# A change to a kernel

A Trainium2 kernel in raw Bass. Each change is traced through the code before it is run; then its result is given, and at the end why.

## The inputs

From the reference program:

~~~python
kernel_name = 'mk_adj_preln_d4_adj_r2_31f38f'
~~~

The reference program's inputs, by name, type and shape:

~~~text
x: float32 [8, 1024, 64]
adj: float32 [1024, 1024]
L0_gnn_H: float32 [1024, 64]
L0_gnn_W: float32 [64, 64]
L0_gnn_W_ind: float32 [64, 64]
L0_gnn_a_node: float32 [64]
L0_gnn_a_gn: float32 [64]
L0_gnn_a_ge: float32 [64]
L0_gnn_fcW: float32 [64, 128]
L0_gnn_fcb: float32 [128]
L0_gnn_av: float32 [128]
L1_gnn_intervention_value: float32 [1, 64]
L1_gnn_W1: float32 [64, 128]
L1_gnn_b1: float32 [64]
L1_gnn_W2: float32 [64, 64]
L1_gnn_b2: float32 [64]
L2_gnn_Wh: float32 [8, 64, 128]
L2_gnn_bh: float32 [8, 128]
L2_gnn_W_out: float32 [1024, 64]
L2_gnn_b_out: float32 [64]
L3_gnn_W: float32 [64, 64]
~~~

## The kernel

This version passes the check below. Parts that the changes do not touch are left out, as marked.

~~~python
from contextlib import ExitStack
import concourse.bass as bass
from concourse import mybir
B, N, F = 8, 1024, 64
E = 64
P = 128
T = N // P
BF = B * F
BP = B // 2
HEADS, HID = 8, 128
HP = HEADS // 2
HALF = 512
EPS = 1e-5
NEG_EDGE = -1e9
NEG_GAT = -1e16
# ... lines 16 to 25 left out
X = mybir.AxisListType.X
class Steps:
    def __init__(self, eng, sem):
        self.eng, self.sem, self.base, self.n = eng, sem, 0, 0
# ... lines 30 to 33 left out
    def wait(self, back=0):
        self.eng.wait_ge(self.sem, self.base + (self.n - back))
def hyper_gat_stack(nc, x, adj, H, W, W_ind, a_node, a_gn, a_ge, fcW, fcb, av, iv, W1, b1, W2, b2,
                    Wh, bh, W_out, b_out, W3, out):
    life = ExitStack()
    with life:
        def sb(name, shape, dt=fp32, scope=life):
            return scope.enter_context(nc.sbuf_tensor(name, shape, dt))
        in_use = []
        def sem(name):
            in_use.append(nc.alloc_semaphore(name=name))
            return in_use[-1]
# ... lines 46 to 49 left out
        ps = life.enter_context(nc.psum_tensor("ps", [P, 8, HALF], fp32))
        bank = [ps[:, i, :] for i in range(8)]
        xs = sb("xs", [P, T, BF])
        hn = sb("hn", [P, T, BF])
# ... lines 54 to 57 left out
        ident = sb("ident", [P, P])
# ... lines 59 to 62 left out
        flags = sb("flags", [1, 2], i32)
# ... lines 64 to 69 left out
        bout_row = sb("bout_row", [P, F])
# ... lines 71 to 98 left out
                def _(eng):
                    eng.wait_ge(mean_done, 1)
                    nc.scalar.activation(scratch[:, :, :], dst[:, :, :], ACT.Square).then_inc(sq_done, 1)
                    eng.wait_ge(v_done, 4 if adds is not None else 3)
                    nc.scalar.activation(ln_std[:, :], ln_sum[:, :], ACT.Sqrt, bias=eps_col[:, :], scale=1.0 / F)\
                        .then_inc(std_done, 1)
# ... lines 105 to 108 left out
                def _(eng):
                    for i, (_, srcs) in enumerate(groups):
                        if i >= 4:
                            eng.wait_ge(emptied[i % 2], (i - 4) // 2 + 1)
                        for j, s in enumerate(srcs):
                            mm = nc.tensor.transpose(bank[i % 4][:, j * P:(j + 1) * P], s, ident[:, :])
                        mm.then_inc(filled, 1)
                @block.vector
                def _(eng):
                    for i in range(0, len(groups), 2):
                        eng.wait_ge(filled, i + 1)
                        nc.vector.tensor_copy(groups[i][0], bank[i % 4][:, :]).then_inc(emptied[0], 1)
                    eng.wait_ge(emptied[0], (len(groups) + 1) // 2)
                @block.scalar
                def _(eng):
                    for i in range(1, len(groups), 2):
                        eng.wait_ge(filled, i + 1)
                        nc.scalar.activation(groups[i][0], bank[i % 4][:, :], ACT.Copy).then_inc(emptied[1], 1)
                    eng.wait_ge(emptied[1], len(groups) // 2)
# ... lines 128 to 132 left out
        adjN = sb("adjN", [P, T, N], scope=l0)
# ... lines 134 to 216 left out
            def _(eng):
                for j in range(4):
                    mm = nc.tensor.transpose(bank[0][:, j * P:(j + 1) * P], raw[:, j, :], ident[:, :])
                mm.then_inc(p_tr, 1)
# ... lines 221 to 242 left out
            def _(eng):
                eng.wait_ge(nb_v, 1)
                nc.scalar.activation(adjR[:, :, :], adjT[:, :, :], ACT.Copy).then_inc(nb_s, 1)
# ... lines 246 to 305 left out
            def _(eng):
                for i in range(T * BP):
                    t, bp = divmod(i, BP)
                    eng.wait_ge(proj_done, i + 1)
                    nc.vector.tensor_copy(hWi[:, t, bp * P:(bp + 1) * P], bank[i % 4][:, 130:258]).then_inc(proj_v, 1)
                eng.wait_ge(proj_v, T * BP)
# ... lines 312 to 421 left out
            def _(eng):
                for bp in range(BP):
                    eng.wait_ge(a_v, 3 * bp + 1)
                    nc.gpsimd.tensor_tensor(LG[:, bp, :], LG[:, bp, :], MT[:, :], ALU.mult).then_inc(a_pool, 1)
# ... lines 426 to 460 left out
            def _(eng):
                nc.scalar.activation(exg[:, :], aggx[:, :], ACT.Exp).then_inc(e_exp, 1)
                eng.wait_ge(e_z, 1)
                for h in range(2):
                    nc.scalar.activation(th[:, h, :, :].rearrange("k b e -> k (b e)"), bank[[1, 4][h]][:, 0:BP * E],
                                         ACT.Tanh, bias=fcb_col[:, :]).then_inc(e_th, 1)
# ... lines 467 to 524 left out
            def _(eng):
                nc.vector.memset(acc[:, :, :], 0.0).then_inc(i_v, 1)
                nc.vector.memset(zacc[:, :, :], 0.0).then_inc(i_v, 1)
                nc.vector.memset(kc[:, :], 0.0).then_inc(i_v, 1)
                eng.wait_ge(i_v, 3)
        def slots_stage(name, count, guarded):
# ... lines 531 to 534 left out
            def body(fn):
                def run(eng):
# ... lines 537 to 539 left out
                    if guarded:
                        need = eng.value_load(flags[0:1, 0:1], min_val=0, max_val=E)
# ... lines 542 to 546 left out
            with nc.Block() as block:
# ... lines 548 to 604 left out
                def vector(eng, i):
                    OWN = 6
# ... lines 607 to 668 left out
            def _(eng):
                nc.vector.memset(neg_one[:, :], -1.0).then_inc(n1, 1)
                eng.wait_ge(n1, 1)
# ... lines 672 to 678 left out
            def _(eng):
                for nt in range(T):
                    for mt in range(T):
                        mm = nc.tensor.matmul(bank[nt][:, :], adjT[:, mt, nt * P:(nt + 1) * P], hWi[:, mt, :],
                                              start=mt == 0, stop=mt == T - 1)
                    mm.then_inc(i_done, 1)
            @block.scalar
            def _(eng):
                for nt in range(T):
                    eng.wait_ge(i_done, nt + 1)
                    nc.scalar.activation(ind[:, nt, :], bank[nt][:, :], ACT.Copy, scale=deg[:, nt:nt + 1])\
                        .then_inc(i_read, 1)
                eng.wait_ge(i_read, T)
# ... lines 692 to 708 left out
        for kind, src in enumerate((ind, acc)):
            transpose_stage(f"pair{kind}_t", natural_to_transposed(src, hT))
            z_d, th_d, sc_d, sc_c = (sem(f"pair{kind}_{s}") for s in ("z", "tanh", "score", "copied"))
            with nc.Block() as block:
                @block.tensor
                def _(eng):
                    def scores(i):
# ... lines 716 to 734 left out
                def _(eng):
                    for i in range(BP * 4):
                        eng.wait_ge(z_d, i + 1)
                        if i >= 2:
                            eng.wait_ge(sc_d, i - 1)
                        nc.scalar.activation(thp[:, i % 2, :], bank[i % 2][:, :], ACT.Tanh, bias=fcb_col[:, :])\
                            .then_inc(th_d, 1)
                @block.vector
                def _(eng):
                    eng.wait_ge(sc_d, BP * 4)
                    nc.vector.tensor_copy(scp[:, kind, :, :].rearrange("p t b -> p (t b)"),
                                          bank[4][:, 0:T * B]).then_inc(sc_c, 1)
                    eng.wait_ge(sc_c, 1)
# ... lines 748 to 767 left out
            def _(eng):
                eng.wait_ge(f_v, 1)
                nc.scalar.activation(dif[:, :, :], dif[:, :, :], ACT.Exp).then_inc(f_s, 1)
# ... lines 771 to 780 left out
            def _(eng):
                for b in range(B):
                    eng.dma_start(hn[0:1, 0, b * F:(b + 1) * F], iv).then_inc(iv_in, 16)
                eng.wait_ge(iv_in, 16 * B)
# ... lines 785 to 789 left out
        with nc.Block() as block:
# ... lines 791 to 840 left out
            def _(eng):
                with eng.Fori(0, MAX_STEPS) as step:
# ... lines 843 to 847 left out
                    for g in range(G):
                        bp, h = divmod(g, 2)
                        eng.wait_ge(h_d, step * G + g + 1)
                        nc.scalar.activation(hidT[:, bp, h * HALF:(h + 1) * HALF], bank[2 + g % 2][:, :], ACT.Relu,
                                             bias=b1_col[:, :]).then_inc(h_c, 1)
                    for g in range(G):
                        bp, h = divmod(g, 2)
                        eng.wait_ge(v_d, step * G + g + 1)
                        nc.scalar.activation(hT[:, bp, h * HALF:(h + 1) * HALF], bank[4 + g % 2][:, :], ACT.Identity,
                                             bias=b2_col[:, :]).then_inc(v_c, 1)
# ... lines 858 to 873 left out
        r2 = sb("r2", [P, T, BF], scope=l2)
# ... lines 875 to 877 left out
            def _(eng):
                nc.vector.tensor_tensor(xs[:, :, :], xs[:, :, :], hn[:, :, :], ALU.add).then_inc(add_done, 1)
                eng.wait_ge(add_done, 1)
# ... lines 881 to 890 left out
            def _(eng):
                for h in range(2):
                    eng.dma_start(Wh_s[h * F:(h + 1) * F, :, :], Wh.rearrange("h f d -> f h d")).then_inc(w_in, 16)
                eng.dma_start(Wo_s[:, :, :], W_out.rearrange("(h d) o -> d h o", d=HID)).then_inc(w_in, 16)
                for h in range(HEADS):
                    eng.dma_start(bh_s[:, h:h + 1], bh[h, :].unsqueeze(1)).then_inc(w_in, 16)
                eng.wait_ge(w_in, 16 * (3 + HEADS))
# ... lines 898 to 909 left out
            def _(eng):
                eng.wait_ge(w_t, 1)
                nc.vector.tensor_copy(WT[:, :, :].rearrange("d h f -> d (h f)"), bank[0][:, :]).then_inc(w_tc, 1)
                eng.wait_ge(g_d, 1)
                nc.vector.tensor_copy(GG[:, :, :].rearrange("f a c -> f (a c)"), bank[1][0:F, :]).then_inc(g_c, 1)
                eng.wait_ge(g_c, 1)
        lo = sb("lo", [P, 1], scope=l2)
# ... lines 917 to 924 left out
        RA, RB, RC = in_xs[:, 0], in_xs[:, 1], in_hn[:, 1]
# ... lines 926 to 940 left out
        low = sb("low", [P, 1], scope=l2a)
        tick = sb("tick", [P, 1], scope=l2a)
# ... lines 943 to 947 left out
        saved = nc.dram_tensor("saved", (2, P, T, BF), fp32).ap()
# ... lines 949 to 951 left out
            def _(eng):
                for j, a in enumerate((xs, hn)):
                    eng.dma_start(saved[j], a[:, :, :]).then_inc(c_out, 16)
                eng.wait_ge(c_out, 32)
# ... lines 956 to 967 left out
            def _(eng):
                nc.scalar.activation(xsp[0][:, :, :], hn[:, :, :], ACT.Copy).then_inc(c_s, 1)
                nc.scalar.activation(adjB[:, :, :], adjT[:, :, :], ACT.Copy).then_inc(c_s2, 1)
                eng.wait_ge(c_s2, 1)
                eng.wait_ge(c_p, 1)
                nc.scalar.activation(xsp[1][:, :, :], r2[:, :, :], ACT.Copy).then_inc(c_s, 1)
# ... lines 974 to 999 left out
        with nc.Block() as block:
            @block.tensor
            def _(eng):
# ... lines 1003 to 1057 left out
                def scores(t, j):
# ... lines 1059 to 1078 left out
                def values(t, k):
# ... lines 1080 to 1154 left out
            def _(eng):
                def gathered(t, bp):
                    eng.wait_ge(f["gathered"], t * 3 * BP + 3 * bp + 1)
                    for a in range(2):
                        src = G_bank[3 * bp % 4][a * F:(a + 1) * F, :]
# ... lines 1160 to 1162 left out
                        ins = nc.scalar.activation(RC[0:F, b, :], src, ACT.Copy)
                    ins.then_inc(f["ga"], 1)
                def adj_out(t):
                    eng.wait_ge(f["adj"], t + 1)
                    eng.wait_ge(f["u"], t * J)
                    nc.scalar.activation(adjc[:, :], bank[2], ACT.Copy).then_inc(f["adj_out"], 1)
# ... lines 1169 to 1173 left out
                def queries_2(t, b):
                    eng.wait_ge(f["yr"], t * B + b + 1)
                    eng.wait_ge(f["y3"], t * B + b)
                    nc.scalar.activation(Y2[:, :], YR[:, :], ACT.Copy).then_inc(f["y2"], 1)
                def transposed(t, k):
                    eng.wait_ge(f["tr"], t * J + k + 1)
                    if k >= 2:
                        eng.wait_ge(f["o"], t * J + k - 1)
                    nc.scalar.activation(PTc[:, k % 2, :], bank[3 + k % 2], ACT.Copy).then_inc(f["tr_out"], 1)
                def heads_transposed(t, w):
                    eng.wait_ge(f["ot"], t * B + w + 1)
                    nc.scalar.activation(oTc[:, :], bank[6], ACT.Copy).then_inc(f["ot_out"], 1)
                def heads_joined(t, w):
                    eng.wait_ge(f["h2"], t * B + w + 1)
                    nc.scalar.activation(r2[:, t, w * F:(w + 1) * F], bank[6][:, 0:F], ACT.Copy)\
                        .then_inc(f["h2_out"], 1)
                def steps(t):
                    for j in range(J):
# ... lines 1192 to 1201 left out
                        nc.scalar.activation(Pc[:, j % 2, :], Uc[:, j % 2, :], ACT.Exp,
                                             bias=nmc[:, j % 2:j % 2 + 1]).then_inc(f["p"], 1)
# ... lines 1204 to 1245 left out
            def _(eng):
                def choice(t, mt):
                    if mt == 0:
                        eng.wait_ge(f["adj"], t)
                    nc.vector.tensor_scalar(Sel[:, mt, :], iota1[:, :], pos[:, mt, column_of(t)], None,
                                            ALU.is_equal).then_inc(f["sel"], 1)
# ... lines 1252 to 1256 left out
                def gathered(t, bp, j):
                    k = 3 * bp + j
                    eng.wait_ge(f["gathered"], t * 3 * BP + k + 1)
                    for a in range(2):
                        src = G_bank[k % 4][a * F:(a + 1) * F, :]
                        b = 2 * bp + a
                        if j == 1:
                            nc.vector.tensor_copy(RB[0:F, b, :], src)
                            ins = nc.vector.tensor_copy(RB[F:P, b, :], src)
                        else:
                            ins = nc.vector.tensor_copy(RC[F:P, b, :], src)
                    ins.then_inc(f["gv"], 1)
                def rows_out(t):
                    for w in range(BP):
                        eng.wait_ge(f["v"], t * BP + w + 1)
                        nc.vector.tensor_copy(Vc[:, 2 * w:2 * w + 2, :, 0:F].rearrange("p b c f -> p (b c) f"),
                                              bank[[5, 6, 7, 5][w]].rearrange("p (g f) -> p g f", f=F))\
                            .then_inc(f["v_out"], 1)
# ... lines 1275 to 1286 left out
                def inverse(t, k):
                    eng.wait_ge(f["o"], t * J + k + 1)
                    if k >= 2:
                        eng.wait_ge(f["norm"], t * J + k - 1)
                    nc.vector.reciprocal(rzc[:, k % 2:k % 2 + 1], O_bank[k % 2][:, F:F + 1]).then_inc(f["rz"], 1)
                def normalised(t, k):
                    eng.wait_ge(f["rz"], t * J + k + 1)
# ... lines 1294 to 1296 left out
                    nc.vector.tensor_scalar(ob[:, w % 2, h * F:(h + 1) * F], O_bank[k % 2][:, 0:F],
                                            rzc[:, k % 2:k % 2 + 1], None, ALU.mult).then_inc(f["norm"], 1)
                def masked(t, j):
# ... lines 1300 to 1304 left out
                    else:
                        eng.wait_ge(f["p"], t * J)
                        eng.wait_ge(f["lo"], t)
# ... lines 1308 to 1311 left out
                    nc.vector.tensor_tensor_reduce(Uc[:, j % 2, :], bank[j % 2], adjc[:, :], 1.0, -3.0e38,
                                                   ALU.mult, ALU.max, mst[:, j:j + 1]).then_inc(f["own"], 1)
                    eng.wait_ge(f["own"], t * J + j + 1)
                    nc.vector.tensor_scalar(nmc[:, j % 2:j % 2 + 1], mst[:, j:j + 1], -1.0, None, ALU.mult)\
                        .then_inc(f["u"], 1)
                def heads_biased(t, w):
                    eng.wait_ge(f["cat"], t * B + w + 1)
                    eng.wait_ge(f["h2"], t * B + w)
                    nc.vector.tensor_tensor(catc[:, :, :], ps[:, 6:8, :].rearrange("p a (c n) -> p (a c) n", n=P),
                                            bh_aq[:, :].unsqueeze(2).to_broadcast([P, HEADS, P]), ALU.add)\
                        .then_inc(f["bias"], 1)
                def heads_leaky(t, w):
                    eng.wait_ge(f["bias"], t * B + w + 1)
                    nc.vector.scalar_tensor_tensor(catc[:, :, :], catc[:, :, :], 0.01, catc[:, :, :],
                                                   ALU.mult, ALU.max).then_inc(f["leaky"], 1)
# ... lines 1327 to 1343 left out
                def tail(t, more):
# ... lines 1345 to 1350 left out
                    nc.vector.tensor_reduce(low[:, :], mst[:, :], X, ALU.min, negate=True).then_inc(f["tmin"], 1)
                    eng.wait_ge(f["tmin"], t + 1)
                    nc.vector.tensor_tensor(lo[:, :], lo[:, :], low[:, :], ALU.max).then_inc(f["lo"], 1)
# ... lines 1354 to 1381 left out
        l2b = ExitStack()
        adjN = sb("adjN2", [P, T, N], scope=l2b)
        xb = sb("xb", [P, T, 2, F], scope=l2b)
        V = sb("V", [P, T, F + 1], scope=l2b)
        kT = sb("kT", [P, N], scope=l2b)
        yT = sb("yT", [P, N], scope=l2b)
        G_s = sb("G_s", [F, P], scope=l2b)
        Wh_p = sb("Wh_p", [P, HID], scope=l2b)
        Wo_p = sb("Wo_p", [P, 2, F], scope=l2b)
        bh_p = sb("bh_p", [P, 2], scope=l2b)
        U = sb("U", [P, 2, N], scope=l2b)
        Pr = sb("Pr", [P, 2, N], scope=l2b)
        PT = sb("PT", [P, 2, N], scope=l2b)
        nm = sb("nm", [P, 2], scope=l2b)
        rz = sb("rz", [P, 2], scope=l2b)
        oh = sb("oh", [P, T, P], scope=l2b)
# ... lines 1398 to 1429 stand in the diff
                def scores(i):
                    eng.wait_ge(q["u"], g0 + i)
                    for h in range(2):
                        mm = nc.tensor.matmul(bank[S_bank[i % 2] + h][:, :], y(i), k(i, h), start=True, stop=True)
                    mm.then_inc(q["s"], 1)
                def transposes(i):
                    eng.wait_ge(q["p"], g0 + i + 1)
                    for h in range(2):
                        eng.wait_ge(q["tv"] if h == 0 else q["ts"], g0 + i)
                        for j in range(4):
                            c = (h * 4 + j) * P
                            mm = nc.tensor.transpose(bank[4 + h][:, j * P:(j + 1) * P], Pr[:, i % 2, c:c + P],
                                                     ident[:, :])
                        mm.then_inc(q["tr"], 1)
                def values(i):
                    eng.wait_ge(q["tv"], g0 + i + 1)
                    eng.wait_ge(q["ts"], g0 + i + 1)
                    eng.wait_ge(q["norm"], g0 + i)
# ... lines 1448 to 1451 left out
                for s in range(tiles + 2):
# ... lines 1453 to 1456 left out
                    if s >= 2:
                        values(s - 2)
            def tiles_scalar(eng, g0, tiles):
                for s in range(tiles + 1):
                    if s < tiles:
                        eng.wait_ge(q["u"], g0 + s + 2)
                        nc.scalar.activation(Pr[:, s % 2, :], U[:, s % 2, :], ACT.Exp, bias=nm[:, s % 2:s % 2 + 1])\
                            .then_inc(q["p"], 1)
                    if s >= 1:
                        i = s - 1
                        eng.wait_ge(q["tr"], (g0 + i) * 2 + 2)
# ... lines 1468 to 1474 stand in the diff
                        eng.wait_ge(q["s"], g0 + i + 1)
# ... lines 1476 to 1509 stand in the diff
                        eng.wait_ge(q["tr"], (g0 + i) * 2 + 1)
                        eng.wait_ge(q["o"], g0 + i)
                        nc.vector.tensor_copy(PT[:, i % 2, 0:HALF], bank[4][:, :]).then_inc(q["tv"], 1)
                    if s >= 2:
                        i = s - 2
                        eng.wait_ge(q["o"], g0 + i + 1)
                        nc.vector.reciprocal(rz[:, i % 2:i % 2 + 1], OP[:, F:F + 1]).then_inc(q["own2"], 1)
                        eng.wait_ge(q["own2"], g0 + i + 1)
                        nc.vector.tensor_scalar(out_of(i), OP[:, 0:F], rz[:, i % 2:i % 2 + 1], None, ALU.mult)\
                            .then_inc(q["norm"], 1)
            with nc.Block() as block:
# ... lines 1521 to 1535 stand in the diff
                        for j in range(4):
                            mm = nc.tensor.transpose(bank[4 + h][:, j * P:(j + 1) * P],
                                                     xb[:, h * 4 + j, :, :].rearrange("p a f -> p (a f)"),
                                                     ident[:, :])
                    mm.then_inc(q["kt"], 1)
                def pair_tensor(eng, b, hp):
                    n = b * HP + hp
                    eng.wait_ge(q["ktc"], b * 4 + 2)
                    eng.wait_ge(q["w"], (n + 1) * 5)
                    for h in range(2):
                        if h == 1:
                            eng.wait_ge(q["yc"], n * 2 + 1)
                        else:
                            eng.wait_ge(q["h2c"], n)
# ... lines 1550 to 1557 left out
                    eng.wait_ge(q["norm"], b * PER_B + (hp + 1) * UNROLL)
                    for h in range(2):
# ... lines 1560 to 1566 left out
                        for a in range(2):
                            s = slice(a * F, (a + 1) * F)
                            nc.tensor.matmul(bank[5][:, :], Wh_p[s, :], oT[s, :],
                                             start=True, stop=True).then_inc(q["cat"], 1)
                            eng.wait_ge(q["catv"], n * 4 + h * 2 + a + 1)
                            for j in range(4):
                                t = h * 4 + j
                                mm = nc.tensor.matmul(
                                    bank[a * 2][:, t * F:(t + 1) * F],
                                    cat[:, j * P:(j + 1) * P], Wo_p[:, a, :], start=True, stop=True)
                            mm.then_inc(q["h2"], 1)
                    eng.wait_ge(q["h2c"], n + 1)
# ... lines 1579 to 1588 stand in the diff
                                     lambda i: kT[0:F, i * P:(i + 1) * P],
                                     lambda i, h: kT[0:F, h * HALF:(h + 1) * HALF])
                        eng.wait_ge(q["norm"], (b + 1) * PER_B)
                block.tensor(body(tensor))
                def pair_scalar(eng, b, hp):
                    n = b * HP + hp
                    eng.wait_ge(q["h2c"], n)
                    for dst, src in ((G_s[:, :], GG[:, hp, :]), (Wh_p[0:F, :], Wh_s[0:F, hp * 2, :]),
                                     (Wh_p[F:P, :], Wh_s[F:P, hp * 2 + 1, :]),
                                     (Wo_p[:, :, :], Wo_s[:, bass.ts(hp, 2), :]),
                                     (bh_p[:, :], bh_s[:, bass.ts(hp, 2)])):
                        nc.scalar.activation(dst, src, ACT.Copy).then_inc(q["w"], 1)
                    for h in range(2):
                        eng.wait_ge(q["y"], n * 2 + h + 1)
                        nc.scalar.activation(yT[:, h * HALF:(h + 1) * HALF], MP[:, :], ACT.Copy)\
                            .then_inc(q["yc"], 1)
                    tiles_scalar(eng, b * PER_B + hp * UNROLL, UNROLL)
                    for c in range(4):
                        h, a = divmod(c, 2)
                        eng.wait_ge(q["cat"], n * 4 + c + 1)
                        eng.wait_ge(q["h2"], n * 4 + c)
                        eng.wait_ge(q["w"], (n + 1) * 5)
                        nc.scalar.activation(cat[:, :], bank[5][:, :], ACT.Identity, bias=bh_p[:, a:a + 1])\
# ... lines 1612 to 1625 stand in the diff
                        tiles_scalar(eng, b * PER_B + (PER_B - T), T)
                block.scalar(body(scalar))
                def pair_vector(eng, b, hp):
                    n = b * HP + hp
                    tiles_vector(eng, b * PER_B + hp * UNROLL, UNROLL, adj_row,
                                 lambda i: oh[:, i % T, (i // T) * F:(i // T + 1) * F])
                    for h in range(2):
                        eng.wait_ge(q["ot"], n * 2 + h + 1)
                        nc.vector.tensor_copy(oT[:, :], bank[4][:, :]).then_inc(q["otc"], 1)
                        for a in range(2):
                            c = h * 2 + a
                            eng.wait_ge(q["catc"], n * 4 + c + 1)
                            nc.vector.scalar_tensor_tensor(cat[:, :], cat[:, :], 0.01, cat[:, :],
                                                           ALU.mult, ALU.max).then_inc(q["catv"], 1)
                    eng.wait_ge(q["h2"], n * 4 + 4)
                    eng.wait_ge(q["h2z"], b + 1)
                    h2f = h2[:, :, :].rearrange("p t f -> p (t f)")
                    nc.vector.tensor_tensor(h2f, h2f, bank[0], ALU.add).then_inc(q["h2v"], 1)
                    eng.wait_ge(q["h2v"], n + 1)
                    nc.vector.tensor_tensor(h2f, h2f, bank[2], ALU.add).then_inc(q["h2c"], 1)
                    eng.wait_ge(q["h2c"], n + 1)
                def vector(eng):
                    def copy_keys(n):
                        eng.wait_ge(q["kt"], n + 1)
# ... lines 1650 to 1666 stand in the diff
                        nc.vector.tensor_tensor(oh[:, :, 0:F], oh[:, :, 0:F],
                                                bout_row[:, :].unsqueeze(1).to_broadcast([P, T, F]), ALU.add)\
                            .then_inc(q["fin"], 1)
                        eng.wait_ge(q["fin"], b * 2 + 1)
                        nc.vector.scalar_tensor_tensor(r2[:, :, bass.ts(b, F)], oh[:, :, 0:F], 0.01, oh[:, :, 0:F],
                                                       ALU.mult, ALU.max).then_inc(q["fin"], 1)
                        eng.wait_ge(q["fin"], b * 2 + 2)
# ... lines 1674 to 1680 stand in the diff
            @block.tensor
            def _(eng):
                nc.tensor.transpose(bank[0][0:1, 0:P], lo[:, :], ident[:, :])
                nc.tensor.transpose(bank[0][0:1, P:2 * P], most[:, 0:1], ident[:, :])
                nc.tensor.transpose(bank[0][0:1, 2 * P:3 * P], most[:, 1:2], ident[:, :]).then_inc(lo_t, 1)
            @block.vector
            def _(eng):
                eng.wait_ge(lo_t, 1)
                nc.vector.tensor_reduce(need[0:1, 0:3], bank[0][0:1, 0:3 * P].rearrange("p (a c) -> p a c", a=3),
                                        X, ALU.max).then_inc(lo_v, 1)
                eng.wait_ge(lo_v, 1)
                for j, limit in enumerate((-SAFE_MAX, float(CAP), 0.0)):
                    nc.vector.tensor_scalar(need[0:1, j:j + 1], need[0:1, j:j + 1], limit, None, ALU.is_gt)\
                        .then_inc(lo_v, 1)
                eng.wait_ge(lo_v, 4)
                nc.vector.tensor_reduce(need[0:1, 3:4], need[0:1, 0:3], X, ALU.max).then_inc(lo_v, 1)
# ... lines 1697 to 1703 stand in the diff
            @block.vector
            def _(eng):
                nc.vector.tensor_tensor(xs[:, :, :], xs[:, :, :], r2[:, :, :], ALU.add)\
                    .then_inc(layernorm_stage_add, 1)
                eng.wait_ge(layernorm_stage_add, 1)
        layernorm_stage("ln3", xs, hn, r2)
        l2.close()
        retire_semaphores()
        l3 = ExitStack()
        dinv = sb("dinv", [P, T], scope=l3)
        z3 = sb("z3", [P, T, BF], scope=l3)
        d_v, d_s = sem("dinv_v"), sem("dinv_s")
        transpose_stage("h3_t", natural_to_transposed(hn, hT))
        with nc.Block() as block:
            @block.vector
            def _(eng):
                eng.wait_ge(d_s, 1)
                nc.vector.reciprocal(dinv[:, :], dinv[:, :]).then_inc(d_v, 1)
                eng.wait_ge(d_v, 1)
            @block.scalar
            def _(eng):
                nc.scalar.activation(dinv[:, :], rows[:, :], ACT.Sqrt, bias=one_col[:, :]).then_inc(d_s, 1)
        z_d, z_c, a_d, a_v, f_v, o_d = (sem(f"l3_{s}") for s in ("z", "z_out", "az", "az_v", "sum_v", "stored"))
        with nc.Block() as block:
# ... lines 1728 to 1745 left out
            def _(eng):
                for t in range(T):
                    eng.wait_ge(z_d, t + 1)
                    nc.scalar.activation(z3[:, t, :], bank[t % 4][:, :], ACT.Copy, scale=dinv[:, t:t + 1])\
                        .then_inc(z_c, 1)
            @block.vector
            def _(eng):
                eng.wait_ge(z_c, T)
                for nt in range(T):
# ... lines 1755 to 1758 left out
                    nc.vector.scalar_tensor_tensor(xs[:, nt, :], hn[:, nt, :], dinv[:, nt:nt + 1], xs[:, nt, :],
                                                   ALU.mult, ALU.add).then_inc(a_v, 1)
            @block.sync
            def _(eng):
                for t in range(T):
                    eng.wait_ge(a_v, t * 2 + 2)
                    eng.dma_start(out.rearrange("b (p t) f -> t p b f", t=T)[t],
                                  xs[:, t, :].rearrange("p (b f) -> p b f", b=B)).then_inc(o_d, 16)
                eng.wait_ge(o_d, 16 * T)
# ... lines 1768 to 1786 left out
~~~

## The check

Each version is built for the chip and then run in the instruction-level simulator with its race detector on. The run must end, and the outputs must be finite and agree with the reference within bounds. A version can fail by a data race, a semaphore race, a deadlock, NaN or inf, wrong values, a read of memory that it has not written, or a refusal by the build. The simulator fills memory that was never written with NaN and refuses most reads of bytes that still belong to an earlier tile.

## Change 1, to the kernel above

~~~diff
--- before.py
+++ after.py
@@ -1398,32 +1398,214 @@
         oT = sb("oT", [P, HALF], scope=l2b)
         cat = sb("cat", [P, HALF], scope=l2b)
         h2 = sb("h2", [P, T, F], scope=l2b)
-        top = sb("top", [P, 3], scope=l2b)
+        kT2 = sb("kT2", [F, 2, N], scope=l2b)
+        V2 = sb("V2", [P, 2, T, F + 1], scope=l2b)
+        top = sb("top", [P, 2, T], scope=l2b)
+        on = sb("on", [P, 2, F], scope=l2b)
+        low = sb("low2", [P, 1], scope=l2b)
+        tick = sb("tick2", [P, 1], scope=l2b)
         S_bank = [0, 2]
         OP, MP = bank[6], bank[7]
-        adj_in = sem("adj_in")
-        with nc.Block() as block:
-            @block.sync
-            def _(eng):
-                for j, a in enumerate((xs, hn)):
-                    eng.dma_start(a[:, :, :], saved[j]).then_inc(adj_in, 16)
-                eng.dma_start(adjN[:, :, :], adj.rearrange("(p t) m -> p t m", t=T)).then_inc(adj_in, 16)
-                eng.wait_ge(adj_in, 48)
         def adj_row(t):
             return adjN[:, t, :].rearrange("p (m q) -> p q m", q=T)
-        def attention_stage(name, general, heads):
+        z = {n: sem(f"second_{n}") for n in (
+            "ones", "kt", "ktc", "v", "s", "own", "u", "p", "trl", "trr", "tv", "ts", "o", "rz", "norm", "out",
+            "adj0", "adj1", "adj2", "back", "tmin", "lo")}
+        def batch(b):
+            return slice(b * F, (b + 1) * F) if isinstance(b, int) else bass.ds(b * F, F)
+        def over_batches(eng, body):
+            with eng.Fori(0, B // 2 - 1) as pair:
+                body(pair * 2, 0, pair * 2 + 1)
+                body(pair * 2 + 1, 1, pair * 2 + 2)
+            body(B - 2, 0, B - 1)
+            body(B - 1, 1, None)
+        with nc.Block() as block:
+            @block.sync
+            def _(eng):
+                rows_of = adj.rearrange("(p t) m -> p t m", t=T)
+                for name, t0, t1 in (("adj0", 0, 1), ("adj1", 1, 3), ("adj2", 3, T)):
+                    eng.dma_start(adjN[:, t0:t1, :], rows_of[:, t0:t1, :]).then_inc(z[name], 16)
+                for j, a in enumerate((xs, hn)):
+                    eng.dma_start(a[:, :, :], saved[j]).then_inc(z["back"], 16)
+                for name in ("adj0", "adj1", "adj2"):
+                    eng.wait_ge(z[name], 16)
+                eng.wait_ge(z["back"], 32)
+            @block.gpsimd
+            def _(eng):
+                nc.gpsimd.memset(V2[:, :, :, F:F + 1], 1.0).then_inc(z["ones"], 1)
+            @block.tensor
+            def _(eng):
+                def keys_wait(b, h):
+                    eng.wait_ge(z["v"], b + 1)
+                    eng.wait_ge(z["ktc"], b * 2 + h)
+                def keys(p, h):
+                    for j in range(4):
+                        mm = nc.tensor.transpose(bank[7][0:F, j * P:(j + 1) * P], V2[:, p, h * 4 + j, 0:F],
+                                                 ident[:, :])
+                    mm.then_inc(z["kt"], 1)
+                def scores(b, p, i):
+                    g = b * T + i
+                    if i == 0:
+                        eng.wait_ge(z["ktc"], (b + 1) * 2)
+                    if not (isinstance(b, int) and b * T + i < 2):
+                        eng.wait_ge(z["u"], b * T + (i - 1))
+                    for h in range(2):
+                        mm = nc.tensor.matmul(bank[2 * (i % 2) + h], kT2[:, p, i * P:(i + 1) * P],
+                                              kT2[:, p, h * HALF:(h + 1) * HALF], start=True, stop=True)
+                    mm.then_inc(z["s"], 1)
+                def transposes(b, i):
+                    g = b * T + i
+                    eng.wait_ge(z["p"], g + 1)
+                    for h, left, done in ((0, "tv", "trl"), (1, "ts", "trr")):
+                        eng.wait_ge(z[left], g)
+                        for j in range(4):
+                            c = (h * 4 + j) * P
+                            mm = nc.tensor.transpose(bank[4 + h][:, j * P:(j + 1) * P], Pr[:, i % 2, c:c + P],
+                                                     ident[:, :])
+                        mm.then_inc(z[done], 1)
+                def values(b, p, i):
+                    g = b * T + i
+                    eng.wait_ge(z["tv"], g + 1)
+                    eng.wait_ge(z["ts"], g + 1)
+                    eng.wait_ge(z["norm"], g)
+                    for mt in range(T):
+                        mm = nc.tensor.matmul(bank[6][:, 0:F + 1], PT[:, i % 2, mt * P:(mt + 1) * P],
+                                              V2[:, p, mt, :], start=mt == 0, stop=mt == T - 1)
+                    mm.then_inc(z["o"], 1)
+                def body(b, p, nxt):
+                    for s in range(2, T + 2):
+                        if s < T:
+                            scores(b, p, s)
+                        elif nxt is not None:
+                            scores(nxt, 1 - p, s - T)
+                        if s - 1 < T:
+                            transposes(b, s - 1)
+                        elif nxt is not None:
+                            transposes(nxt, s - 1 - T)
+                        if nxt is not None and s in (4, 5):
+                            keys_wait(nxt, s - 4)
+                        values(b, p, s - 2)
+                        if nxt is not None and s in (4, 5):
+                            keys(1 - p, s - 4)
+                eng.wait_ge(z["ones"], 1)
+                for h in range(2):
+                    keys_wait(0, h)
+                    keys(0, h)
+                scores(0, 0, 0)
+                scores(0, 0, 1)
+                transposes(0, 0)
+                over_batches(eng, body)
+            @block.scalar
+            def _(eng):
+                def keys(b, p, h):
+                    eng.wait_ge(z["kt"], b * 2 + (h + 1))
+                    nc.scalar.activation(kT2[:, p, h * HALF:(h + 1) * HALF], bank[7][0:F, :], ACT.Copy)\
+                        .then_inc(z["ktc"], 1)
+                def rows_out(b, p):
+                    nc.scalar.activation(V2[:, p, :, 0:F], r2[:, :, batch(b)], ACT.Copy).then_inc(z["v"], 1)
+                def weights(b, i):
+                    g = b * T + i
+                    eng.wait_ge(z["u"], g + 1)
+                    if not (isinstance(b, int) and b * T + i < 2):
+                        eng.wait_ge(z["trr"], b * T + (i - 1))
+                    nc.scalar.activation(Pr[:, i % 2, :], U[:, i % 2, :], ACT.Exp, bias=nm[:, i % 2:i % 2 + 1])\
+                        .then_inc(z["p"], 1)
+                def transposed(b, i):
+                    g = b * T + i
+                    eng.wait_ge(z["trr"], g + 1)
+                    if not (isinstance(b, int) and b * T + i < 2):
+                        eng.wait_ge(z["o"], b * T + (i - 1))
+                    nc.scalar.activation(PT[:, i % 2, HALF:N], bank[5], ACT.Copy).then_inc(z["ts"], 1)
+                def body(b, p, nxt):
+                    for s in range(2, T + 2):
+                        if s - 1 < T:
+                            transposed(b, s - 1)
+                        elif nxt is not None:
+                            transposed(nxt, s - 1 - T)
+                        if s < T:
+                            weights(b, s)
+                        elif nxt is not None:
+                            weights(nxt, s - T)
+                        if nxt is not None and s == 3:
+                            eng.wait_ge(z["s"], b * T)
+                            eng.wait_ge(z["o"], b * T)
+                            rows_out(nxt, 1 - p)
+                        if nxt is not None and s in (4, 5):
+                            keys(nxt, 1 - p, s - 4)
+                rows_out(0, 0)
+                keys(0, 0, 0)
+                keys(0, 0, 1)
+                weights(0, 0)
+                transposed(0, 0)
+                weights(0, 1)
+                over_batches(eng, body)
+            @block.vector
+            def _(eng):
+                def masked(b, p, i):
+                    g = b * T + i
+                    if isinstance(b, int) and b == 0:
+                        if i in (0, 1, 3):
+                            eng.wait_ge(z[{0: "adj0", 1: "adj1", 3: "adj2"}[i]], 16)
+                    eng.wait_ge(z["s"], g + 1)
+                    if not (isinstance(b, int) and b * T + i < 2):
+                        eng.wait_ge(z["p"], b * T + (i - 1))
+                    nc.vector.memset(tick[:, :], 0.0)
+                    nc.vector.tensor_tensor_reduce(
+                        U[:, i % 2, :].rearrange("p (q m) -> p q m", q=T),
+                        ps[:, 2 * (i % 2):2 * (i % 2) + 2, :].rearrange("p h (q m) -> p (h q) m", q=4),
+                        adj_row(i), 1.0, -3.0e38, ALU.mult, ALU.max, top[:, p, i:i + 1]).then_inc(z["own"], 1)
+                    eng.wait_ge(z["own"], g + 1)
+                    nc.vector.tensor_scalar(nm[:, i % 2:i % 2 + 1], top[:, p, i:i + 1], -1.0, None, ALU.mult)\
+                        .then_inc(z["u"], 1)
+                def transposed(b, i):
+                    g = b * T + i
+                    eng.wait_ge(z["trl"], g + 1)
+                    if not (isinstance(b, int) and b * T + i < 2):
+                        eng.wait_ge(z["o"], b * T + (i - 1))
+                    nc.vector.tensor_copy(PT[:, i % 2, 0:HALF], bank[4]).then_inc(z["tv"], 1)
+                def normalised(b, i):
+                    g = b * T + i
+                    eng.wait_ge(z["o"], g + 1)
+                    eng.wait_ge(z["norm"], b * T + max(i - 1, 0))
+                    eng.wait_ge(z["out"], b * T + max(i - 1, 0))
+                    nc.vector.reciprocal(rz[:, i % 2:i % 2 + 1], bank[6][:, F:F + 1]).then_inc(z["rz"], 1)
+                    eng.wait_ge(z["rz"], g + 1)
+                    nc.vector.scalar_tensor_tensor(on[:, i % 2, :], bank[6][:, 0:F], rz[:, i % 2:i % 2 + 1],
+                                                   bout_row[:, :], ALU.mult, ALU.add).then_inc(z["norm"], 1)
+                    eng.wait_ge(z["norm"], g + 1)
+                    nc.vector.scalar_tensor_tensor(r2[:, i, batch(b)], on[:, i % 2, :], 0.01, on[:, i % 2, :],
+                                                   ALU.mult, ALU.max).then_inc(z["out"], 1)
+                def body(b, p, nxt):
+                    for s in range(2, T + 2):
+                        if s < T:
+                            masked(b, p, s)
+                        elif nxt is not None:
+                            if s == T:
+                                eng.wait_ge(z["lo"], b)
+                            masked(nxt, 1 - p, s - T)
+                        if s - 1 < T:
+                            transposed(b, s - 1)
+                        elif nxt is not None:
+                            transposed(nxt, s - 1 - T)
+                        normalised(b, s - 2)
+                    nc.vector.tensor_reduce(low[:, :], top[:, p, :], X, ALU.min, negate=True)\
+                        .then_inc(z["tmin"], 1)
+                    eng.wait_ge(z["tmin"], b + 1)
+                    nc.vector.tensor_tensor(lo[:, :], lo[:, :], low[:, :], ALU.max).then_inc(z["lo"], 1)
+                masked(0, 0, 0)
+                masked(0, 0, 1)
+                transposed(0, 0)
+                over_batches(eng, body)
+        def attention_stage(name):
             names = ("pool", "s", "u", "p", "tr", "tv", "ts", "o", "norm", "own", "x", "kt", "ktc", "y", "yc",
                      "ot", "otc", "cat", "catc", "catv", "h2", "h2c", "own2", "w")
             q = {n: sem(f"{name}_{n}") for n in names}
             UNROLL = 2 * T
-            PER_B = (HP * UNROLL if heads else 0) + T
+            PER_B = HP * UNROLL + T
             def body(fn):
                 def run(eng):
-                    if general:
-                        need = eng.value_load(flags[0:1, 1:2], min_val=0, max_val=1)
-                        with eng.If(need > 0):
-                            fn(eng)
-                    else:
+                    need = eng.value_load(flags[0:1, 1:2], min_val=0, max_val=1)
+                    with eng.If(need > 0):
                         fn(eng)
                 return run
             def tiles_tensor(eng, g0, tiles, y, k):
@@ -1468,7 +1650,7 @@
                         eng.wait_ge(q["o"], g0 + i - 1 + 1) if i >= 1 else eng.wait_ge(q["o"], g0)
                         nc.scalar.activation(PT[:, i % 2, HALF:N], bank[5][:, :], ACT.Copy).then_inc(q["ts"], 1)
             def tiles_vector(eng, g0, tiles, row, out_of):
-                OWN = 4 if general else 2
+                OWN = 4
                 for s in range(tiles + 2):
                     if s < tiles:
                         i, t = s, s % T
@@ -1476,34 +1658,21 @@
                         eng.wait_ge(q["p"], g0 + i - 1 if i >= 1 else g0)
                         m = nm[:, i % 2:i % 2 + 1]
                         sc2 = [bank[S_bank[i % 2] + h][:, :] for h in range(2)]
-                        if not general:
-                            nc.vector.memset(top[:, 2:3], 0.0)
-                            nc.vector.tensor_tensor_reduce(
-                                U[:, i % 2, :].rearrange("p (q m) -> p q m", q=T),
-                                ps[:, S_bank[i % 2]:S_bank[i % 2] + 2, :].rearrange("p h (q m) -> p (h q) m", q=4),
-                                row(t), 1.0, -3.0e38, ALU.mult, ALU.max, top[:, i % 2:i % 2 + 1])\
-                                .then_inc(q["own"], 1)
-                            eng.wait_ge(q["own"], (g0 + i) * OWN + 1)
-                            nc.vector.tensor_scalar(m, top[:, i % 2:i % 2 + 1], -1.0, None, ALU.mult)\
-                                .then_inc(q["own"], 1)
-                            n = 1
-                        else:
-                            for h in range(2):
-                                ins = nc.vector.tensor_tensor(
-                                    U[:, i % 2, h * HALF:(h + 1) * HALF].rearrange("p (q m) -> p q m", q=4),
-                                    sc2[h].rearrange("p (q m) -> p q m", q=4), row(t)[:, h * 4:h * 4 + 4, :],
-                                    ALU.mult)
-                            ins.then_inc(q["own"], 1)
-                            eng.wait_ge(q["own"], (g0 + i) * OWN + 1)
-                            nc.vector.tensor_scalar(Pr[:, i % 2, :], U[:, i % 2, :], 0.0, NEG_GAT,
-                                                    ALU.is_equal, ALU.mult).then_inc(q["own"], 1)
-                            eng.wait_ge(q["own"], (g0 + i) * OWN + 2)
-                            nc.vector.tensor_tensor(U[:, i % 2, :], U[:, i % 2, :], Pr[:, i % 2, :], ALU.add)\
-                                .then_inc(q["own"], 1)
-                            eng.wait_ge(q["own"], (g0 + i) * OWN + 3)
-                            n = 3
-                            nc.vector.tensor_reduce(m, U[:, i % 2, :], X, ALU.max, negate=True).then_inc(q["own"], 1)
-                        eng.wait_ge(q["own"], (g0 + i) * OWN + n + 1)
+                        for h in range(2):
+                            ins = nc.vector.tensor_tensor(
+                                U[:, i % 2, h * HALF:(h + 1) * HALF].rearrange("p (q m) -> p q m", q=4),
+                                sc2[h].rearrange("p (q m) -> p q m", q=4), row(t)[:, h * 4:h * 4 + 4, :],
+                                ALU.mult)
+                        ins.then_inc(q["own"], 1)
+                        eng.wait_ge(q["own"], (g0 + i) * OWN + 1)
+                        nc.vector.tensor_scalar(Pr[:, i % 2, :], U[:, i % 2, :], 0.0, NEG_GAT,
+                                                ALU.is_equal, ALU.mult).then_inc(q["own"], 1)
+                        eng.wait_ge(q["own"], (g0 + i) * OWN + 2)
+                        nc.vector.tensor_tensor(U[:, i % 2, :], U[:, i % 2, :], Pr[:, i % 2, :], ALU.add)\
+                            .then_inc(q["own"], 1)
+                        eng.wait_ge(q["own"], (g0 + i) * OWN + 3)
+                        nc.vector.tensor_reduce(m, U[:, i % 2, :], X, ALU.max, negate=True).then_inc(q["own"], 1)
+                        eng.wait_ge(q["own"], (g0 + i + 1) * OWN)
                         nc.vector.tensor_tensor(lo[:, :], lo[:, :], m, ALU.max).then_inc(q["u"], 1)
                     if 1 <= s <= tiles:
                         i = s - 1
@@ -1521,15 +1690,14 @@
                 def pool(eng):
                     nc.gpsimd.memset(V[:, :, F:F + 1], 1.0).then_inc(q["pool"], 1)
                     eng.wait_ge(q["pool"], 1)
-                    if heads:
-                        with eng.Fori(0, B) as b:
-                            eng.wait_ge(q["norm"], b * PER_B)
-                            xv = hn[:, :, bass.ts(b, F)]
-                            nc.gpsimd.tensor_copy(xb[:, :, 0, :], xv)
-                            nc.gpsimd.tensor_copy(xb[:, :, 1, :], xv)
-                            nc.gpsimd.tensor_copy(V[:, :, 0:F], xv).then_inc(q["x"], 1)
+                    with eng.Fori(0, B) as b:
+                        eng.wait_ge(q["norm"], b * PER_B)
+                        xv = hn[:, :, bass.ts(b, F)]
+                        nc.gpsimd.tensor_copy(xb[:, :, 0, :], xv)
+                        nc.gpsimd.tensor_copy(xb[:, :, 1, :], xv)
+                        nc.gpsimd.tensor_copy(V[:, :, 0:F], xv).then_inc(q["x"], 1)
                 block.gpsimd(body(pool))
-                KEYS = 2 if heads else 1
+                KEYS = 2
                 def keys_tensor(eng, n):
                     eng.wait_ge(q["x"], n + 1)
                     for h in range(2):
@@ -1579,10 +1747,9 @@
                 def tensor(eng):
                     eng.wait_ge(q["pool"], 1)
                     with eng.Fori(0, B) as b:
-                        if heads:
-                            keys_tensor(eng, b * KEYS)
-                            with eng.Fori(0, HP) as hp:
-                                pair_tensor(eng, b, hp)
+                        keys_tensor(eng, b * KEYS)
+                        with eng.Fori(0, HP) as hp:
+                            pair_tensor(eng, b, hp)
                         keys_tensor(eng, b * KEYS + KEYS - 1)
                         eng.wait_ge(q["ktc"], (b + 1) * KEYS * 2)
                         tiles_tensor(eng, b * PER_B + (PER_B - T), T,
@@ -1612,14 +1779,10 @@
                             .then_inc(q["catc"], 1)
                 def scalar(eng):
                     with eng.Fori(0, B) as b:
-                        if heads:
-                            with eng.Fori(0, HP) as hp:
-                                pair_scalar(eng, b, hp)
-                            eng.wait_ge(q["h2c"], (b + 1) * HP)
-                            src = h2[:, :, :]
-                        else:
-                            eng.wait_ge(q["norm"], b * PER_B)
-                            src = r2[:, :, bass.ts(b, F)]
+                        with eng.Fori(0, HP) as hp:
+                            pair_scalar(eng, b, hp)
+                        eng.wait_ge(q["h2c"], (b + 1) * HP)
+                        src = h2[:, :, :]
                         for a in range(2):
                             nc.scalar.activation(xb[:, :, a, :], src, ACT.Copy)
                         nc.scalar.activation(V[:, :, 0:F], src, ACT.Copy).then_inc(q["x"], 1)
@@ -1650,17 +1813,13 @@
                         for h in range(2):
                             nc.vector.tensor_copy(kT[:, h * HALF:(h + 1) * HALF], bank[4 + h][:, :])\
                                 .then_inc(q["ktc"], 1)
-                    if heads:
-                        nc.vector.memset(lo[:, :], NEG_GAT * 4).then_inc(q["u"], 1)
-                    else:
-                        nc.vector.memset(nm[:, :], 0.0).then_inc(q["u"], 1)
+                    nc.vector.memset(lo[:, :], NEG_GAT * 4).then_inc(q["u"], 1)
                     eng.wait_ge(q["u"], 1)
                     with eng.Fori(0, B) as b:
-                        if heads:
-                            copy_keys(b * KEYS)
-                            nc.vector.memset(h2[:, :, :], 0.0).then_inc(q["h2z"], 1)
-                            with eng.Fori(0, HP) as hp:
-                                pair_vector(eng, b, hp)
+                        copy_keys(b * KEYS)
+                        nc.vector.memset(h2[:, :, :], 0.0).then_inc(q["h2z"], 1)
+                        with eng.Fori(0, HP) as hp:
+                            pair_vector(eng, b, hp)
                         copy_keys(b * KEYS + KEYS - 1)
                         tiles_vector(eng, b * PER_B + (PER_B - T), T, adj_row, lambda i: oh[:, i, 0:F])
                         eng.wait_ge(q["norm"], (b + 1) * PER_B)
@@ -1674,7 +1833,6 @@
                 for n in ("h2z", "h2v", "fin"):
                     q[n] = sem(f"{name}_{n}")
                 block.vector(body(vector))
-        attention_stage("gat2", False, False)
         lo_t, lo_v = sem("lo_t"), sem("lo_v")
         need = sb("need", [1, 4], scope=l2b)
         with nc.Block() as block:
@@ -1697,7 +1855,7 @@
                 eng.wait_ge(lo_v, 5)
                 nc.vector.tensor_copy(flags[0:1, 1:2], need[0:1, 3:4]).then_inc(lo_v, 1)
                 eng.wait_ge(lo_v, 6)
-        attention_stage("gat_any", True, True)
+        attention_stage("gat_any")
         l2b.close()
         layernorm_stage_add = sem("add2")
         with nc.Block() as block:
~~~

### Trace

1. The hunks, in order.
   - Buffers: `top` becomes [P, 2, T]; `kT2`, `V2`, `on`, `low2` and `tick2` are added.
   - The restore block is merged into a new compute block. Row loads now use `adj0`, `adj1`, `adj2`, and the restores of `xs` and `hn` use `back`.
   - Tensor, scalar, vector and gpsimd bodies for the second attention are written out under the semaphores `z`. They use banks 0-3 (scores), 4-5 (weight transposes), 6 (values) and 7 (keys), with `over_batches` as the loop.
   - `attention_stage` loses `general` and `heads`: `PER_B = HP * UNROLL + T`, `OWN = 4`, `KEYS = 2`. The `gat2` call goes away, and `gat_any` stays guarded by the flag.

2. Loop skeleton. `over_batches` runs `eng.Fori(0, B // 2 - 1)`, which is `Fori(0, 3)`, with `body(pair * 2, 0, pair * 2 + 1)` and `body(pair * 2 + 1, 1, pair * 2 + 2)`. Batches 0 to 5 therefore come from a loop variable. Batches 6 and 7 come after it as Python integers. The body is traced once and `b` is an expression, which is why `batch(b)` tests `isinstance(b, int)` and otherwise uses `bass.ds`. Each body covers s = 2..9; tiles 0 and 1 of batch 0 belong to the prologue.

3. Keys on the tensor engine. The first trip needs `v` >= 1 and `ktc` >= 0 for h=0, then `ktc` >= 1 for h=1. The scalar prologue gives `rows_out(0, 0)` (v=1), then two key copies (ktc=1, 2). For `nxt` = 1, `keys_wait(1, 0)` needs v >= 2 and ktc >= 2. Scalar issues `rows_out` at s=3, and its copies at s=4 and s=5 wait for kt >= 3 and 4. Could the engines wait on each other here? At s=4 the tensor engine waits for v before `values(b, 0, 2)`, and v comes from scalar s=3. That step needs only `o` >= b*T and `s` >= b*T, besides the tile-2 transposes and the weights of tile 3. `transposes(b, 2)` is issued at tensor s=3, and `scores(b, p, 3)` before it. At s=5, `ktc` >= 3 needs the scalar copy at s=4, which follows `weights(b, 4)`; that needs scores of tile 4, issued at tensor s=4. No cycle.

4. Reuse of `V2` and `kT2`. `rows_out(nxt, 1 - p)` overwrites the half last read by batch b-1. Its `values` are covered by `eng.wait_ge(z["o"], b * T)`, and its `scores` by `eng.wait_ge(z["s"], b * T)`. For b=0 both are 0 and the half is fresh. The ones column is written by gpsimd, and `eng.wait_ge(z["ones"], 1)` precedes every tensor read. Closed.

5. Score banks. Tile g uses banks 2*(i%2) and the next, after `u` >= g-1; this counts tiles 0..g-2, and T=8 keeps the parity across batches. The vector reads them after `s` >= g+1. `U` is reused after `p` >= g-1, `Pr` after `trr` >= g-1. Does `trr` also cover the left half? In `transposes` the left four transposes come first, and the Trainium skill's TensorE page says matmuls complete in program order. So `trr` covers both halves. Closed.

6. `PT`, bank 6 and the outputs. `PT` halves are overwritten after `o` >= g-1. `values` waits for `norm` >= g, and `norm` of a tile follows its reciprocal through `rz`. For `on`, `normalised` at i=2 waits for `out` >= b*T+1, which covers tile 0; at i=0 it waits for b*T, covering tile 7 of the batch before. The `r2` columns of batch b are written while `rows_out(nxt)` reads batch b+1, so the columns are disjoint. `scalar_tensor_tensor` has one PSUM tensor, one SBUF tensor and an SBUF scalar, legal by the one-PSUM-input rule.

7. `top` and `lo`. Batch b fills `top[:, p, :]`. Before `masked(nxt, 1 - p, 0)` overwrites the other half, `lo` >= b is waited for, which follows batch b-1's reduction. `low` is written by the batch-b reduction after that same wait (s=8); in the last two bodies, batch 7 has `nxt` None, so that wait is skipped. Is `low` protected there? Batch 7's reduce could overwrite `low` while batch 6's `lo` update reads it; no `lo` >= 7 wait appears in that body. Eight tiles of other vector work with waits lie between. The vector queue is FIFO, and every later vector increment awaited on the same engine implies that earlier work has run far past. This is a weak spot at most, not a certain one.

8. Adjacency rows. The loads are separate:
   `for name, t0, t1 in (("adj0", 0, 1), ("adj1", 1, 3), ("adj2", 3, T))`.
   Rows 3..7 signal `adj2` only. The vector reads `adj_row(i)` in `masked`, and the only vector waits are under
   `if isinstance(b, int) and b == 0:` then `if i in (0, 1, 3):`.
   Which calls have integer b equal to 0? Only the prologue: `masked(0, 0, 0)` waits for `adj0` and `masked(0, 0, 1)` waits for `adj1`. Tile 2 (row 2) is covered by `adj1`. Tile 3 of batch 0 is reached in `over_batches` at s=3 with b = `pair * 2`, a loop expression. `isinstance(b, int)` is False, so no `adj2` wait is emitted. Integers come back only at b=6 and 7, where `b == 0` fails.

9. Could something else order that read? The wait for `adj2` does exist on the sync engine: `for name in ("adj0", "adj1", "adj2"): eng.wait_ge(z[name], 16)`. Sync then increments nothing that vector awaits, so this orders only the end of the block. The other vector waits before tile 3 are `s`, `p`, `own`, `trl`, `o`, `norm`, `rz` and `out`. They come from compute engines fed by `r2`, none of which waits for `adj2`. Waiting for `adj1` does not help: the Trainium skill's DMA page says two DMAs are not ordered by queue or engine, only by their completion semaphore, and `adj2` is issued later anyway. So `adjN[:, 3:8, :]` is written by the DMA and read by `nc.vector.tensor_tensor_reduce` with nothing between them.

10. Size of the exposure. `adj2` moves 5 of 8 rows, 128 * 5 * 1024 * 4 bytes, about 2.6 MB. At the page's 436 GB/s this takes about 6 µs, after about 1.6 MB of the earlier loads. Tile 3 follows tile 1 by two tiles, so the read may truly come before the bytes land. Even if it does not, the order is missing on every schedule.

11. Remaining places. `gat_any`: `OWN = 4` matches its four `own` increments, and the last wait `(g0 + i + 1) * OWN` equals the old `(g0 + i) * 4 + 4`. The `lo` memset still raises `u` to 1. The vector body of the new block ends without waiting for the last `out` and `lo`; whether the block end drains is not printed.

12. Weighing. Key reuse, banks and `OWN` hold. The ordering of batch 7's `low` is minor. The missing `adj2` wait on the vector engine is structural and is met in the first loop trip, at tile 3 of batch 0. An unordered DMA write against a vector read is what the race detector reports; a read of not yet written bytes is the alternative face of the same fault. The forecast is a data race.

Verdict before the run: it fails with a data race (chance of passing: 4 in 100).

### Result

The version failed with a data race.

~~~text
RaceCondition: Single-core race (core 0)
READ(adjN2) without proper synchronization with prior op WRITE(adjN2) that updates second_adj2 to 16, but this READ only waited on second_adj2 >= 0. The prior op is SDMA packets on HWDGE queue of SP (qSPDynamicHW) engines 0,1,2,3,4,5,6,7,8,9,10,11,12,13,14,15 (#48 on engine 0).
Prior Instruction I-10294 :  SP DMACopy out=[dt.float32@adjN2_set+3072:[[8192, 128], [1, 5120]]] in=[dt.float32@in_adj_dram_set+3072:[[8192, 128], [1, 5120]]] queue=qSPDynamicHW mode=Copy oob_is_err=True cce_op=AluOpType.bypass single_packet=False ant_dge_precooked=True  update:S[second_adj2]+=16
Current Instruction I-11585 : DVE TENSOR_TENSOR_REDUCE_MULT_MAX out=[dt.float32@U_set+1024:[[2048, 128], [1, 1024]], dt.float32@top_set+3:[[16, 128], [1, 1]]] in=[dt.float32@ps_set+1024:[[4096, 128], [1, 1024]], dt.float32@adjN2_set+3072:[[8192, 128], [1, 8], [8, 128]], -300000000000000000000000000000000000000, 1] isa_opcode=175 verify=True op_name=TENSOR_TENSOR_REDUCE_MULT_MAX rd1_en=True subdim=0 shape=CustomDveShape.STT imm2=0.0 row=1 perf_max=0 stateful=False 
~~~

## Trying a fix

Steps 8 and 9 found it: the DVE read at `adjN2_set+3072` is row 3, loaded by I-10294 under `second_adj2`, which I-11585 awaited only to 0. `masked` must await 16 at `i == 3` for loop values too. The unawaited final `out` and `lo` are mended as well.

~~~diff
--- before.py
+++ after.py
@@ -1544,5 +1544,5 @@
                 def masked(b, p, i):
                     g = b * T + i
-                    if isinstance(b, int) and b == 0:
+                    if i == 3 or (isinstance(b, int) and b == 0):
                         if i in (0, 1, 3):
                             eng.wait_ge(z[{0: "adj0", 1: "adj1", 3: "adj2"}[i]], 16)
@@ -1597,4 +1597,6 @@
                 transposed(0, 0)
                 over_batches(eng, body)
+                eng.wait_ge(z["out"], B * T)
+                eng.wait_ge(z["lo"], B)
         def attention_stage(name):
             names = ("pool", "s", "u", "p", "tr", "tv", "ts", "o", "norm", "own", "x", "kt", "ktc", "y", "yc",
~~~

Every tile 3 now waits for `adj2` >= 16, a count that is reached once and never lowered, so rows 3 to 7 are ordered and later batches pass at once. The final waits ask for 64 `out` and 8 `lo` increments, exactly what eight bodies give, so neither can deadlock. The main risk is a fault hidden behind the first, such as `low` in batch 7, where only later awaited vector work separates read and overwrite. Chance of passing: 84 in 100.

The patched version passed the check.

The run confirms that awaiting `adj2` before every tile 3 removes the reported race, and that the waits for 64 `out` and 8 `lo` increments end; the patched version was not run on a chip. The first hunk cures the fault and keeps the split row loads; later trips find the count already reached. The run does not prove that the closing waits were needed.

## Why change 1 failed

The rule is from the Trainium skill's DMA page: only the full completion count, awaited before the read, shows that the data has landed. Before the change, the sync engine ended the separate restore block with `eng.wait_ge(adj_in, 48)`, so all rows were in before the block that reads them. On a chip, tile 3 may multiply by stale bytes; how often is not run.

The trace in hindsight. Step 8 decided it, by asking which calls have an integer `b` equal to 0; step 9 closed the other routes to an order. The result bears out the missing order in step 10; whether the rows arrive late was not run. Step 7's weak spot over `low` rested partly on a general argument about vector's queue. The patched version leaves the order of batch 7's overwrite of `low` as it was and passed, so the checker does not object to it. The patched version's run does not settle step 11's doubt about the end of the block, because that version adds waits there.

To carry over. When a wait is guarded by a Python test on an index that may be a loop expression, list the calls that satisfy the test while the code is being built. Check that the full count of each separately signalled DMA load is awaited before its first read, either by the reading engine or by an engine whose later signal or closing barrier the reading engine awaits.
